# A change to a kernel

A Trainium2 kernel in raw Bass. Each change is traced through the code before it is run; then its result is given, and at the end why.

## The inputs

From the reference program:

~~~python
kernel_name = 'mk_adaln_d1_jaxref_r2_6effe8'
~~~

The reference program's inputs, by name, type and shape:

~~~text
L0_attn_x: float32 [4, 2048, 512]
L0_attn_W_qkv: float32 [512, 1536]
L0_attn_b_qkv: float32 [1536]
L0_attn_W_proj: float32 [512, 512]
L0_attn_b_proj: float32 [512]
L0_ffn_attn_mask: bool [2048, 2048]
L0_ffn_Wg: float32 [512, 16]
L0_ffn_Wq: float32 [16, 512, 64]
L0_ffn_bq: float32 [16, 64]
L0_ffn_Wkv: float32 [16, 512, 128]
L0_ffn_bkv: float32 [16, 128]
L0_ffn_Wo: float32 [16, 64, 512]
L0_ffn_bo: float32 [512]
L0_ffn_ln_g: float32 [512]
L0_ffn_ln_b: float32 [512]
L0_c: float32 [4, 512]
L0_wmod: float32 [512, 3072]
~~~

## The kernel

This version passes the check below. Parts that the changes do not touch are left out, as marked.

~~~python
from contextlib import ExitStack
import concourse.bass as bass
from concourse import mybir
ALU = mybir.AluOpType
ACT = mybir.ActivationFunctionType
AX = mybir.AxisListType
F32 = mybir.dt.float32
F16 = mybir.dt.float16
BF16 = mybir.dt.bfloat16
P = 128
EPS = 1e-5
W_SCALE = 64.0
M_SCALE = 256.0
MASKED = -1e30
def wait_value(count):
    return max(count, 0) if isinstance(count, int) else count
def adaln_block_kernel(nc, x, w_qkv, b_qkv, w_proj, b_proj, ln_g, ln_b, c, w_mod, b_cols, rope, out):
    B, T, C = x.shape
    N_QKV = w_qkv.shape[1]
    HS = 32
    H = C // HS
    HG = P // HS
    NG = H // HG
    KC = C // P
    NT = T // P
    QC = 512
    TPC = QC // P
    NC_ = T // QC
    GW = HG * 3 * HS
    R = 3 * HS
    RM = R + 2
    SCALE = float(HS) ** -0.5
    STEPS = [(cq, kt) for cq in range(NC_) for kt in range(TPC * (cq + 1))]
    UNITS = [(qt, kc) for qt in range(NT) for kc in range(qt // TPC + 1)]
    NS = len(STEPS)
    assert len(UNITS) == NS
    PAIRS = [s for s, (cq, kt) in enumerate(STEPS) if kt < TPC * cq and kt % 2 == 0]
    NP = len(PAIRS)
    LEAVE = {cq: max(i for i, (q, _) in enumerate(STEPS) if q == cq) + 1 for cq in range(NC_ - 1)}
    LEAVE[NC_ - 1] = -1
    FAST = {"leave": 0, 0: 1, 1: 1, 2: 2, 3: 2, "norm": 2, "high": 3, "low": 4, "store": 5}
    LATE = {0: 2, 1: 2, 2: 3, 3: 3, "norm": 3, "high": 4, "low": 4, "store": 5}
    SLOW = {"leave": 0, 0: 1, 1: 2, 2: 3, 3: 4, "norm": 4, "high": 5, "low": 6, "store": 7}
    def leaving(s, stage, own):
        for cq, at in LEAVE.items():
            steps = LATE if cq == NC_ - 1 else FAST if own else SLOW
            if stage in steps and at + steps[stage] == s:
                return cq
        return None
    T0 = (NT - NT // 3 - 1) // 2
    HEAD_AT = {6 + 2 * k: k for k in range(NT)}
    OWN_AT = {start + 2 * k: TPC * cq + k for cq, start in enumerate((12, 20, 31)) for k in range(TPC)}
    FIRST_TAIL = 2
    def tail_at(g, first, last):
        if first:
            return {}
        if g < 2:
            return {s: g * T0 + k for k, s in enumerate((2, 8, 16, 24, 30))}
        if g == (2 if last else 3):
            return {s: 2 * T0 + k for k, s in enumerate((2, 8, 14, 20, 26, 30))}
        return {}
    def head_at(g, last):
        return HEAD_AT if g == 2 and not last else {}
    def own_at(g, last):
        return OWN_AT if g == NG - 1 and last else {}
    def product_load(s, tail, head):
        def width(s):
            cq, kt = STEPS[s]
            return (TPC - max(kt - TPC * cq, 0)) / TPC
        load = 4 * width(s)
        if s > 0:
            load += 4.2 * width(s - 1)
            if STEPS[s - 1][1] >= TPC * STEPS[s - 1][0]:
                load += 4.2 * width(s - 1)
        return load + 4.2 * (s - 3 in PAIRS) + 6 * (s in tail) + 2 * (s in head)
    def vector_load(s, tail, head):
        load = 2.4 * sum(leaving(s, part, False) is not None for part in range(TPC))
        load += sum(c * (s - at in tail) for at, c in ((0, 1.7), (2, 2.2), (4, 4), (6, 2.2), (8, 4)))
        return load + 2.2 * (s + 2 in head)
    def unit_plan(tail, head):
        fits = lambda r: [min(5, max(0, r * product_load(s, tail, head) - vector_load(s, tail, head))) for s in range(NS)]
        r = 0.0
        while sum(fits(r)) < NS * HG:
            r += 0.01
        plan, k, done = [], 0, 0.0
        for room in fits(r):
            done += room
            upto = min(NS * HG, k + 5, int(done + 0.5))
            plan.append([(i // HG, i % HG) for i in range(k, upto)])
            k = upto
        assert k == NS * HG
        return plan
    ot_d = nc.dram_tensor("attn_out_T", (B, P, NG, 2, T), F16, kind="Internal").ap()
    mod_d = nc.dram_tensor("modulation", (B, 8, C), F32, kind="Internal").ap()
    w16_d = nc.dram_tensor("w_qkv_halves", (P, 2, KC, N_QKV), F16, kind="Internal").ap()
    with ExitStack() as ctx:
        def sb(name, shape, dt):
            return ctx.enter_context(nc.sbuf_tensor(name, shape, dt))
        def sem(name):
            return ctx.enter_context(nc.semaphore(name))
        hT = sb("hT", [P, 2, KC, T], F16)
        wg = sb("wg", [P, 2, KC, GW], F16)
        wp16 = sb("wp16", [P, 2, KC, C], F16)
        qk = sb("qk", [P, 2, 2, HG, T], F16)
        v32 = sb("v32", [P, 2, NT, HG * HS], F32)
        prob = sb("prob", [P, 3, 2, 2, QC], F32)
        psum2 = sb("psum2", [P, 2, 2, QC], F32)
        bc = sb("bc", [P, 6, C], F32)
        bv = sb("bv", [P, HG * HS], F32)
        bqk = sb("bqk", [P, NG * 2], F32)
        turn = sb("turn", [P, 2, 2, QC], F32)
        xs = sb("xs", [P, 2, C], F32)
        wk = sb("wk", [P, 2, C], F32)
        x1 = sb("x1", [P, 2, C], F32)
        otin = sb("otin", [P, 2, NG, 2, 2 * P], F16)
        xr = sb("xr", [P, 2, QC], F32)
        xw = sb("xw", [P, 2, QC], F32)
        half = sb("half", [P, 2, 2, QC], F16)
        osum = sb("osum", [P, QC], F32)
        dsum = sb("dsum", [P, QC], F32)
        ot16 = sb("ot16", [P, 2, QC], F16)
        mpart = sb("mpart", [P, HG, NT, NC_], F32)
        nmax = sb("nmax", [P, HG * NT], F32)
        nm16 = sb("nm16", [P, 2, HG * NT], F16)
        mrow = sb("mrow", [P, P], F16)
        ident = sb("ident", [P, P], F32)
        ident16 = sb("ident16", [P, P], F16)
        identb = sb("identb", [P, P], BF16)
        mask_qk = sb("mask_qk", [P, P], BF16)
# ... lines 130 to 133 left out
        colmod = sb("colmod", [P, 2, KC], F32)
        stats = sb("stats", [P, 2, 6], F32)
        mv = sb("mv", [P, 2, 2], F32)
        mv2 = sb("mv2", [P, 2, 2], F32)
        rstd = sb("rstd", [P, 2, 1], F32)
        rstd2 = sb("rstd2", [P, 2, 1], F32)
        vare = sb("vare", [P, 2, 1], F32)
        shift = sb("shift", [P, 2, 1], F32)
        neg_half = sb("neg_half", [P, 1], F32)
        neg_one = sb("neg_one", [P, 1], F32)
        eps_t = sb("eps_t", [P, 1], F32)
        stage_w = hT[:].rearrange("p a k t -> p (a k t)").bitcast(F32)
        stage_wqkv = stage_w[:, 0:KC * N_QKV].rearrange("p (k n) -> p k n", k=KC)
        stage_wproj = stage_w[:, KC * N_QKV:KC * (N_QKV + C)].rearrange("p (k n) -> p k n", k=KC)
        stage_wmod = qk[:].rearrange("p a b h t -> p (a b h t)").bitcast(F32)[:, 0:KC * 6 * C].rearrange(
            "p (k n) -> p k n", k=KC)
        stage_w16 = prob[:].rearrange("p a b h q -> p (a b h q)").bitcast(F16).rearrange(
            "p (a k n) -> p a k n", a=2, k=KC)
        rows = qk[:].rearrange("p a b h t -> p (a b h t)").bitcast(F32)[0:B, KC * 6 * C:(KC * 6 + 8) * C].rearrange(
            "p (m n) -> p m n", n=C)
        prow = v32[:].rearrange("p a t n -> p (a t n)")[0:B, 0:5 * C].rearrange("p (m n) -> p m n", n=C)
        end_x = psum2[:].rearrange("p a h q -> p (a h) q")
        end_wk, end_x1 = (prob[:].rearrange("p a b h q -> p (a b h) q")[:, TPC * i:TPC * (i + 1), :] for i in range(2))
        def tail_buffers(b, t):
            if isinstance(b, int) and b == B - 1 and t >= NT - TPC:
                i = t - (NT - TPC)
                return end_x[:, i, :], end_wk[:, i, :], end_x1[:, i, :]
            return xs[:, t % 2, :], wk[:, t % 2, :], x1[:, t % 2, :]
        NBK = 3
        ps_scores = [ctx.enter_context(nc.psum_tensor(f"ps_scores{i}", [P, QC], F32)) for i in range(NBK)]
        ps_out = ctx.enter_context(nc.psum_tensor("ps_out", [P, QC], F32))
        ps_den = ctx.enter_context(nc.psum_tensor("ps_den", [P, QC], F32))
        ring = [ctx.enter_context(nc.psum_tensor(f"ring{i}", [P, QC], F32)) for i in range(NBK)]
        mod_banks = ps_scores + [ps_out, ps_den, ring[2]]
        c_ld, w_ld, wm_ld, row_ld, rope_ld = (sem(n) for n in ("c_ld", "w_ld", "wm_ld", "row_ld", "rope_ld"))
        w_hi, wqkv_split, wproj_split, w_st = (sem(n) for n in ("w_hi", "wqkv_split", "wproj_split", "w_st"))
        consts, silu_e, silu_done, mod_mm, mod_row, mod_st, scale_rows = (
            sem(n) for n in ("consts", "silu_e", "silu_done", "mod_mm", "mod_row", "mod_st", "scale_rows"))
        turn_done, turn_free = sem("turn_done"), sem("turn_free")
        col_ld, bc_ld, ot_dma = (sem(n) for n in ("col_ld", "bc_ld", "ot_dma"))
        x_ld, ot_ld, out_dma = ([sem(f"{n}{i}") for i in range(2)] for n in ("x_ld", "ot_ld", "out_dma"))
        wg_ld = sem("wg_ld")
        head_stat, head_rstd, head_norm, head_scaled, head_hi, head_done = (
            sem(n) for n in ("head_stat", "head_rstd", "head_norm", "head_scaled", "head_hi", "head_done"))
        qk_mm, v_mm, x_evac, v_evac, turned, hi_done, lo_done = (
            sem(n) for n in ("qk_mm", "v_mm", "x_evac", "v_evac", "turned", "hi_done", "lo_done"))
        turn_ld = [sem(f"turn_ld{i}") for i in range(2)]
        stack_dma = [sem(f"stack_dma{i}") for i in range(2)]
        ring_full, ring_free = sem("ring_full"), sem("ring_free")
        max_split, max_turned, max_rows, max_dma = (
            sem(n) for n in ("max_split", "max_turned", "max_rows", "max_dma"))
        scores_done, exp_done, prob_used, pair_sum, pair_used = (
            sem(n) for n in ("scores_done", "exp_done", "prob_used", "pair_sum", "pair_used"))
        sums_left, recip_done, out_normed, out_hi, out_split, end_split = (
            sem(n) for n in ("sums_left", "recip_done", "out_normed", "out_hi", "out_split", "end_split"))
        tail_x_bias, tail_x1_sum, tail_stats1, tail_rstd1, tail_x1_shift, tail_stats2, tail_rstd2, tail_done = (
            sem(n) for n in ("tail_x_bias", "tail_x1_sum", "tail_stats1", "tail_rstd1", "tail_x1_shift",
                             "tail_stats2", "tail_rstd2", "tail_done"))
        def job_base(b):
            return NT // 2 if isinstance(b, int) and b == 0 else NT * b
        freed_by = ["dve"] * (NS * HG)
        for b in range(B):
            for g in range(NG):
                last = b == B - 1
                tail, head, own = tail_at(g, b == 0, last), head_at(g, last), own_at(g, last)
                plan = unit_plan(tail, head)
                for s in range(NS):
                    freed_by += ["dve"] * (0 if last and g == NG - 1 else len(plan[s]))
                    freed_by += ["dve"] * ((s in tail) + (s in own)) + ["act"] * (s in head)
        freed_by += ["dve"] * TPC
# ... lines 204 to 209 left out
        def job(G, c, kind):
            return 2 * (NC_ * G + c) + kind
        def batches(body):
            n = NS * HG
            for b in range(B):
                n = body(b, b == 0, b == B - 1, n)
            return n
        block = ctx.enter_context(nc.Block())
        @block.sync
        def _(sp):
            def load_x(b, t, to=None):
                if not isinstance(b, int):
                    sp.wait_ge(mod_st, 32)
                sp.dma_start(xs[:, t % 2, :] if to is None else to, x[b, t * P:(t + 1) * P, :]).then_inc(x_ld[t % 2], 16)
            def load_columns(b):
                with nc.allow_non_contiguous_dma(reason="a batch's columns of the modulation, 1024 words"):
                    for i in range(2):
                        sp.dma_start(colmod[:, i, :], mod_d[b, i, :].rearrange("(k p) -> p k", p=P)).then_inc(col_ld, 16)
            def load_group(g):
                sp.dma_start(wg[:].rearrange("p a k n -> p (a k) n"), w16_d[:, :, :, g * GW:(g + 1) * GW].rearrange(
                    "p a k n -> p (a k) n")).then_inc(wg_ld, 16)
                sp.dma_start(bv[:], b_qkv[g * GW + 2 * P:(g + 1) * GW].rearrange("(a n) -> a n", a=1).to_broadcast(
                    [P, P])).then_inc(wg_ld, 16)
# ... lines 233 to 247 left out
            sp.wait_ge(mod_st, 16)
            load_columns(0)
            for t in range(2, NT):
                sp.wait_ge(head_norm, t - 1)
                load_x(0, t)
                if t == 3:
                    sp.wait_ge(w_st, 16)
                    load_group(0)
                    sp.wait_ge(mod_row, 2)
                    sp.dma_start(mod_d[:, 2:8, :], rows[:, 2:8, :]).then_inc(mod_st, 16)
            sp.wait_ge(mod_st, 32)
            def load_turn(S):
                if S >= 2:
                    sp.wait_ge(turned, 2 * (S - 1))
                c = S % NC_
                sp.dma_start(turn[:, S % 2], rope[:, :, c * QC:(c + 1) * QC]).then_inc(turn_ld[S % 2], 16)
            def stack_halves(G, c, kind):
                j = job(G, c, kind)
                sp.wait_ge(lo_done, j + 1)
                for r, a in enumerate((0, 0, 1) if kind == 0 else (0, 1, 0)):
                    sp.dma_start(qk[r * HS:(r + 1) * HS, G % 2, kind, :, c * QC:(c + 1) * QC],
                                 half[:, kind, a, :]).then_inc(stack_dma[kind], 16)
            def qkv(G, before, row_load, tail_load):
                for c in range(NC_):
                    if c > 0:
                        stack_halves(G, c - 1, 1)
                    if G < NG * B - 1 or c < NC_ - 1:
                        load_turn(NC_ * G + c + 1)
                    if c == 0 and before is not None:
                        maxima_rows(before, before % 2)
                    if c == 0:
                        row_load()
                    stack_halves(G, c, 0)
                    if c == 2:
                        tail_load()
                stack_halves(G, NC_ - 1, 1)
            def maxima_rows(G, par):
                sp.wait_ge(max_rows, G + 1)
                for i in range(2):
                    sp.dma_start(qk[R + i:R + i + 1, par, 0, :, :].rearrange("p h (t q) -> p (h t) q", q=P),
                                 mrow[i * HG * NT:(i + 1) * HG * NT, :]).then_inc(max_dma, 16)
            def rows_load(b):
                sp.wait_ge(tail_done, wait_value(NT * b))
                sp.wait_ge(mod_st, 32)
                sp.dma_start(bc[:], mod_d[b, 2:8, :].rearrange("(a m) n -> a m n", a=1).to_broadcast(
                    [P, 6, C])).then_inc(bc_ld, 16)
            def tail_loads(b, t, xs_use, count):
                Z = NT * b + t
                if t % TPC == 0:
                    cq = t // TPC
                    sp.wait_ge(ot_dma, 16 * (NG * NC_ * (b + 1) - NC_ + cq + 1))
                if t % 2 == 0:
                    if t >= 4:
                        sp.wait_ge(tail_stats1, Z - 2)
                    sp.wait_ge(mod_st, 32)
                    sp.dma_start(otin[:, t // 2 % 2], ot_d[b, :, :, :, t * P:(t + 2) * P]).then_inc(ot_ld[t // 2 % 2], 16)
                sp.wait_ge(xs_use, count)
                load_x(b, t)
            def store_out(b, t):
                sp.wait_ge(tail_done, NT * b + t + 1)
                sp.wait_ge(mod_st, 32)
                sp.dma_start(out[b, t * P:(t + 1) * P, :], tail_buffers(b, t)[2]).then_inc(out_dma[t % 2], 16)
            def end_attention(t):
                sp.wait_ge(tail_stats1, NT * (B - 1) + t - 2)
                sp.dma_start(otin[:, t // 2 % 2, 0:NG - 1], ot_d[B - 1, :, 0:NG - 1, :, t * P:(t + 2) * P]).then_inc(
                    ot_ld[t // 2 % 2], 16)
            def body(b, first, last, n):
                for g in range(NG):
                    tail, head, own = tail_at(g, first, last), head_at(g, last), own_at(g, last)
                    def row_load():
                        if 0 in tail.values():
                            rows_load(b - 1)
                    def tail_load(at):
                        if at in tail:
                            t = tail[at]
                            Z = NT * (b - 1) + t
                            if t < 2 or (t < 2 * T0 + 2 and t >= 2 * T0 and not last):
                                tail_loads(b - 1, t, head_norm, NT * (b + 1 + (t > 1)))
                            else:
                                tail_loads(b - 1, t, tail_done, Z - 1)
                    if last and g == NG - 1:
                        maxima_rows(NG * b + g, g % 2)
                    else:
                        qkv(NG * b + g + 1, NG * b + g, row_load, lambda: tail_load(FIRST_TAIL))
                    if not (last and g >= NG - 2):
                        sp.wait_ge(v_evac, NC_ * (NG * b + g + 2))
                        load_group((g + 2) % NG)
                    for s in range(NS):
                        cq = leaving(s, "store", bool(own))
                        if cq == NC_ - 1 and g == 0 and not first:
# ... lines 338 to 348 left out
                        if s - 2 in own:
                            store_out(b, own[s - 2])
                        if own and s == NS - 2:
                            sp.wait_ge(pair_used, NP * (NG * B - 1))
                            sp.wait_ge(tail_x_bias, NT * B - TPC)
                            for t in range(NT - TPC, NT):
# ... lines 355 to 365 left out
            def store_ot(b, g, cq):
                sp.wait_ge(out_split, NC_ * (NG * b + g) + cq + 1)
                sp.wait_ge(mod_st, 32)
                sp.dma_start(ot_d[b, :, g, :, cq * QC:(cq + 1) * QC], ot16[:]).then_inc(ot_dma, 16)
            load_turn(0)
            qkv(0, None, lambda: None, lambda: None)
# ... lines 372 to 379 left out
        def _(pool):
# ... lines 381 to 398 left out
            def inv_std(dst, src):
                pool.tensor_tensor(vare[:, 0, :], src[:, 1:2], eps_t[:], ALU.add)
                pool.drain()
                return pool.tensor_tensor(dst, vare[:, 0, :], neg_half[:], ALU.pow)
            def head_tile(b, t):
                pool.wait_ge(head_stat, NT * b + t + 1)
                inverse = inv_std(rstd[:, t % 2, :], mv[:, t % 2, :])
                if b == 0:
                    inverse.then_inc(head_rstd, 1)
                else:
                    pool.tensor_tensor(shift[:, t % 2, :], mv[:, t % 2, 0:1], neg_one[:], ALU.mult)
                    pool.drain()
                    pool.tensor_tensor(shift[:, t % 2, :], shift[:, t % 2, :], rstd[:, t % 2, :], ALU.mult).then_inc(
                        head_rstd, 1)
            def head_low(b, t):
                pool.wait_ge(head_hi, NT * b + t + 1)
                pool.tensor_tensor(hT[:, 1, :, t * P:(t + 1) * P], x1[:, t % 2, :].rearrange("p (k q) -> p k q", k=KC),
                                   hT[:, 0, :, t * P:(t + 1) * P], ALU.subtract).then_inc(head_done, 1)
            def add_pair(G, j):
                s = PAIRS[j]
                for p in range(2):
                    pool.wait_ge(exp_done, HG * (NS * G + s + 1) + 2 * p + 2)
                    pool.wait_ge(pair_used, wait_value(NP * G + j))
                    pool.tensor_tensor(psum2[:, p, 0], prob[:, s % 3, p, 0], prob[:, (s + 1) % 3, p, 0], ALU.add)
                    pool.tensor_tensor(psum2[:, p, 1], prob[:, s % 3, p, 1], prob[:, (s + 1) % 3, p, 1],
                                       ALU.add).then_inc(pair_sum, 1)
            def out_norm(G, cq):
                pool.wait_ge(recip_done, TPC * (NC_ * G + cq + 1))
                pool.tensor_tensor(osum[:], osum[:], dsum[:], ALU.mult).then_inc(out_normed, 1)
            def out_low(G, cq):
                pool.wait_ge(out_hi, NC_ * G + cq + 1)
                pool.tensor_tensor(ot16[:, 1, :], osum[:], ot16[:, 0, :],
                                   ALU.subtract).then_inc(out_split, 1)
            def tail_x(b, t, job):
                if t == 0:
                    pool.wait_ge(bc_ld, 16 * (b + 1))
                x_, _, _ = tail_buffers(b, t)
                pool.wait_ge(x_ld[t % 2], 16 * (job + 1))
                pool.tensor_tensor(x_, x_, bc[:, 1, :], ALU.add).then_inc(tail_x_bias, 1)
            def tail_stage(b, t, stage, use, job):
                Z = NT * b + t
# ... lines 440 to 451 left out
            def tail_inverse1(b, t):
                pool.wait_ge(tail_stats1, NT * b + t + 1)
                inv_std(rstd[:, t % 2, :], mv[:, t % 2, :]).then_inc(tail_rstd1, 1)
                x_, _, x1_ = tail_buffers(b, t)
                pool.tensor_tensor(x_, x1_, bc[:, 5, :], ALU.add).then_inc(tail_x1_shift, 1)
            def tail_inverse2(b, t):
                pool.drain()
                pool.wait_ge(tail_stats2, NT * b + t + 1)
                inv_std(rstd2[:, t % 2, :], mv2[:, t % 2, :]).then_inc(tail_rstd2, 1)
# ... lines 461 to 470 left out
            def body(b, first, last, n):
                jobs = job_base(b)
                for g in range(NG):
                    G = NG * b + g
                    nxt = not (last and g == NG - 1)
                    pool.drain()
                    tail, head, own = tail_at(g, first, last), head_at(g, last), own_at(g, last)
                    plan = unit_plan(tail, head)
                    uses = {}
                    for s in range(NS):
                        if nxt:
                            n += len(plan[s])
                        if s in tail:
                            uses[tail[s]] = n
                        n += (s in tail) + (s in head) + (s in own)
                        if s - 1 in PAIRS and nxt:
                            add_pair(G, PAIRS.index(s - 1))
                        for stage in (0, 1, 3):
                            if s - 2 * stage in tail:
                                t = tail[s - 2 * stage]
                                job = jobs + t // 2 + (NT // 2 if t >= 2 * T0 and not last else 0)
                                tail_stage(b - 1, t, stage, uses[t], job)
                        if s in own:
# ... lines 494 to 504 left out
                        for stage, out_stage in (("norm", out_norm), ("low", out_low)):
                            cq = leaving(s, stage, bool(own))
                            if cq is not None and not (cq == NC_ - 1 and g == 0 and first):
                                out_stage(G - (cq == NC_ - 1), cq)
                return n
            batches(body)
            for t in range(NT - TPC, NT):
# ... lines 512 to 519 left out
        def _(act):
# ... lines 521 to 527 left out
            for t in range(NT):
# ... lines 529 to 531 left out
                for k in range(KC):
                    scaled = act.activation(x1[:, t % 2, k * P:(k + 1) * P], ring[t % NBK][:, k * P:(k + 1) * P],
                                            ACT.Identity, bias=colmod[:, 0, k:k + 1], scale=colmod[:, 1, k:k + 1])
                scaled.then_inc(turn_free, 1)
                act.drain()
                act.copy(hT[:, 0, :, t * P:(t + 1) * P],
                         x1[:, t % 2, :].rearrange("p (k q) -> p k q", k=KC)).then_inc(head_hi, 1)
            def leave_qk(G, g, c, kind):
                j = job(G, c, kind)
                act.wait_ge(qk_mm, j + 1)
                act.wait_ge(lo_done, wait_value(j - 1))
                bias = bqk[:, 2 * g + kind:2 * g + kind + 1]
                for lo in (0, P // 2):
                    hi = P // 2 - lo
                    act.activation(xw[lo:lo + P // 2, j % 2, :], ps_scores[kind][hi:hi + P // 2, :], ACT.Identity,
                                   bias=bias[hi:hi + P // 2, :], scale=1.0 / W_SCALE)
                act.activation(xr[:, j % 2, :], ps_scores[kind][:, :], ACT.Identity, bias=bias,
                               scale=1.0 / W_SCALE).then_inc(x_evac, 1)
            def high(G, c, kind):
                j = job(G, c, kind)
                act.wait_ge(turned, j + 1)
                act.wait_ge(stack_dma[kind], 48 * (NC_ * G + c))
                act.copy(half[:, kind, 0, :], xr[:, j % 2, :]).then_inc(hi_done, 1)
            def qkv(G, g, before):
                for c in range(NC_):
                    leave_qk(G, g, c, 0)
                    leave_qk(G, g, c, 1)
                    if c == 0 and before is not None:
                        maxima(before)
                    if c < NC_ - 1:
                        for kind in range(2):
                            high(G, c, kind)
            def maxima(G):
                act.wait_ge(max_turned, G + 1)
                act.wait_ge(max_dma, 32 * G)
                act.copy(mrow[:], ring[0][:, 0:P // 2].bitcast(F16)).then_inc(max_rows, 1)
            act.wait_ge(rope_ld, 16)
            qkv(0, 0, None)
            for kind in range(2):
                high(0, NC_ - 1, kind)
            def body(b, first, last, n):
                for g in range(NG):
                    G = NG * b + g
                    nxt = not (last and g == NG - 1)
                    if nxt:
                        qkv(G + 1, (g + 1) % NG, G)
                    else:
                        maxima(G)
                    tail, head, own = tail_at(g, b == 0, last), head_at(g, last), own_at(g, last)
                    plan = unit_plan(tail, head)
                    turns = {}
                    for s, (cq, kt) in enumerate(STEPS):
                        w = QC - P * max(kt - TPC * cq, 0)
                        S = NS * G + s
                        n += (len(plan[s]) if nxt else 0) + (s in tail) + (s in own)
                        if s in head:
                            turns[s] = n
                            n += 1
                        for h in range(HG):
                            p = h // 2
                            act.wait_ge(scores_done, HG * S + h + 1)
                            act.wait_ge(prob_used, wait_value(S - 2 if s >= 3 else NS * G))
                            if s < 3:
                                act.wait_ge(pair_sum, wait_value(2 * NP * G))
                            elif nxt and (s - 3 in PAIRS or s - 4 in PAIRS):
                                j = PAIRS.index(s - 3 if s - 3 in PAIRS else s - 4)
                                act.wait_ge(pair_sum, 2 * (NP * G + j) + p + 1)
                            act.activation(prob[:, s % 3, p, h % 2, 0:w], ps_scores[(HG * s + h) % NBK][:, 0:w], ACT.Exp,
                                           scale=SCALE).then_inc(exp_done, 1)
                            if s == 0 and h % 2 == 1 and nxt:
                                high(G + 1, NC_ - 1, h // 2)
                            if h == 0 and s - 1 in head:
                                head_evac(b + 1, head[s - 1], turns[s - 1])
                            if h == 2 and s + 1 in head:
                                head_normed(b + 1, head[s + 1])
                        if s - 1 in head:
                            head_high(b + 1, head[s - 1])
                        out = leaving(s, "leave", bool(own))
                        if out is not None:
                            leave(G, out)
                        out = leaving(s, "high", bool(own))
                        if out is not None and not (out == NC_ - 1 and g == 0 and first):
                            out_high(G - (out == NC_ - 1), out)
                    leave(G, NC_ - 1)
                return n
            def head_normed(b, t):
                act.wait_ge(head_rstd, NT * b + t + 1)
                if t == 0 and b > 1:
                    act.wait_ge(tail_done, NT * (b - 2) + 2 * T0)
                act.activation(wk[:, t % 2, :], xs[:, t % 2, :], ACT.Identity, bias=shift[:, t % 2, :],
                               scale=rstd[:, t % 2, :]).then_inc(head_norm, 1)
            def head_evac(b, t, use):
                if t == 0:
                    act.wait_ge(col_ld, 32 * (b + 1))
                    for i in range(2):
                        act.wait_ge(out_dma[i], wait_value(16 * (NT // 2 * (b - 2) + T0)))
                act.wait_ge(head_done, NT * b + t - 1)
                act.wait_ge(ring_full, use + 1)
                for k in range(KC):
                    scaled = act.activation(x1[:, t % 2, k * P:(k + 1) * P], ring[use % NBK][:, k * P:(k + 1) * P],
                                            ACT.Identity, bias=colmod[:, 0, k:k + 1], scale=colmod[:, 1, k:k + 1])
                scaled.then_inc(turn_free, 1)
                act.drain().then_inc(head_scaled, 1)
            def head_high(b, t):
                act.copy(hT[:, 0, :, t * P:(t + 1) * P],
                         x1[:, t % 2, :].rearrange("p (k q) -> p k q", k=KC)).then_inc(head_hi, 1)
            def leave(G, cq):
                last_step = NS * G + max(i for i, (q, _) in enumerate(STEPS) if q == cq)
                act.wait_ge(prob_used, last_step + 1)
                act.wait_ge(out_split, wait_value(NC_ * G + cq))
                act.copy(dsum[:], ps_den[:])
                act.copy(osum[:], ps_out[:]).then_inc(sums_left, 1)
            def out_high(G, cq):
                act.wait_ge(out_normed, NC_ * G + cq + 1)
                act.wait_ge(ot_dma, wait_value(16 * (NC_ * G + cq)))
                act.copy(ot16[:, 0, :], osum[:]).then_inc(out_hi, 1)
            batches(body)
        @block.vector
        def _(dve):
            def head_stats(b, t, job):
                dve.wait_ge(x_ld[t % 2], 16 * (job + 1))
                dve.wait_ge(head_rstd, wait_value(NT * b + t - 1))
                dve.bn_stats(stats[:, t % 2, :], xs[:, t % 2, :])
                dve.drain()
                dve.bn_aggr(mv[:, t % 2, :], stats[:, t % 2, :]).then_inc(head_stat, 1)
            def head_normed(b, t):
                dve.wait_ge(head_rstd, NT * b + t + 1)
                dve.tensor_scalar(wk[:, t % 2, :], xs[:, t % 2, :], mv[:, t % 2, 0:1], rstd[:, t % 2, :],
                                  ALU.subtract, ALU.mult).then_inc(head_norm, 1)
            dve.wait_ge(silu_e, 1)
            dve.tensor_scalar(eT[:], eT[:], 1.0, None, ALU.add)
# ... lines 663 to 667 left out
            for i, (st, dst, done) in enumerate(((stage_wqkv, stage_w16, wqkv_split), (stage_wproj, wp16, wproj_split))):
                dve.wait_ge(w_hi, i + 1)
                dve.scalar_tensor_tensor(dst[:, 1], st, W_SCALE, dst[:, 0], ALU.mult, ALU.subtract).then_inc(done, 1)
            for t in range(2):
                head_stats(0, t, 0)
                head_normed(0, t)
            dve.wait_ge(row_ld, 48)
            for j in range(6):
# ... lines 676 to 686 left out
                elif j == 4:
                    dve.tensor_scalar(rows[:, 4, :], src, 1.0, None, ALU.add)
                else:
                    dve.tensor_copy(gate, src)
                    dve.drain()
# ... lines 692 to 699 left out
                    if j == 2:
                        dve.tensor_scalar(rows[:, 2, :], gate, 1.0 / W_SCALE, None, ALU.mult)
                        dve.tensor_tensor(rows[:, 3, :], gate, prow[:, 0, :], ALU.mult)
                    else:
                        dve.tensor_tensor(rows[:, 6, :], gate, prow[:, 1, :], ALU.mult)
                        dve.tensor_tensor(rows[:, 7, :], gate, prow[:, 2, :], ALU.mult)
                    dve.drain()
            dve.drain().then_inc(mod_row, 1)
            dve.memset(mpart[:], -3e38)
            dve.drain()
            def turned_parts(G, c, kind):
                j = job(G, c, kind)
                S = NC_ * G + c
                dve.wait_ge(turn_ld[S % 2], 16 * (S // 2 + 1))
                dve.wait_ge(x_evac, j + 1)
                dve.tensor_tensor(xw[:, j % 2, :], xw[:, j % 2, :], turn[:, S % 2, 1, :], ALU.mult)
                dve.tensor_tensor(xr[:, j % 2, :], xr[:, j % 2, :], turn[:, S % 2, 0, :], ALU.mult)
                dve.drain()
            def turned_sum(G, c, kind):
                j = job(G, c, kind)
                dve.tensor_tensor(xr[:, j % 2, :], xr[:, j % 2, :], xw[:, j % 2, :], ALU.add).then_inc(turned, 1)
            def low(G, c, kind):
                j = job(G, c, kind)
                dve.wait_ge(hi_done, j + 1)
                dve.tensor_tensor(half[:, kind, 1, :], xr[:, j % 2, :], half[:, kind, 0, :], ALU.subtract).then_inc(lo_done, 1)
            def leave_v(G, c):
                dve.wait_ge(v_mm, NC_ * G + c + 1)
                bias = bv[:].rearrange("p (o n) -> p o n", o=1).to_broadcast([P, TPC, P])
                dve.scalar_tensor_tensor(v32[:, G % 2, TPC * c:TPC * (c + 1), :],
                                         ps_scores[2][:].rearrange("p (t n) -> p t n", t=TPC), 1.0 / W_SCALE, bias,
                                         ALU.mult, ALU.add).then_inc(v_evac, 1)
            def qkv(G):
                for c in range(NC_):
                    turned_parts(G, c, 0)
                    turned_sum(G, c, 0)
                    if c == NC_ - 1:
                        leave_v(G, c)
                    turned_parts(G, c, 1)
                    turned_sum(G, c, 1)
                    if c < NC_ - 1:
                        leave_v(G, c)
                        for kind in range(2):
                            low(G, c, kind)
            def unit_max(h, u, use):
                qt, kc = UNITS[u]
                w = min(QC, P * (qt + 1) - QC * kc)
                dve.wait_ge(ring_full, use + 1)
                dve.tensor_reduce(mpart[:, h, qt, kc:kc + 1], ring[use % NBK][:, 0:w], AX.X, ALU.max).then_inc(ring_free, 1)
            def maxima(G):
                dve.drain()
                dve.wait_ge(max_turned, wait_value(G))
                dve.tensor_reduce(nmax[:], mpart[:].rearrange("p h t k -> p (h t) k"), AX.X, ALU.max, negate=True)
                dve.drain()
                dve.tensor_scalar(nm16[:, 0, :], nmax[:], 1.0 / M_SCALE, None, ALU.mult)
                dve.drain()
                dve.scalar_tensor_tensor(nm16[:, 1, :], nmax[:], 1.0 / M_SCALE, nm16[:, 0, :], ALU.mult,
                                         ALU.subtract).then_inc(max_split, 1)
            def out_reciprocal(G, cq, part):
                dve.wait_ge(sums_left, NC_ * G + cq + 1)
                cols = slice(part * P, (part + 1) * P)
                dve.reciprocal(dsum[:, cols], dsum[:, cols]).then_inc(recip_done, 1)
            def out_parts(G, g, s, parts, first, own):
                for part in parts:
                    cq = leaving(s, part, own)
                    if cq is not None and not (cq == NC_ - 1 and g == 0 and first):
                        out_reciprocal(G - (cq == NC_ - 1), cq, part)
            def tail_product(b, t, use):
                dve.wait_ge(ring_full, use + 1)
                if t >= 2:
                    dve.wait_ge(tail_done, NT * b + t - 1)
                if t in (2 * T0, 2 * T0 + 1) and b < B - 2:
                    dve.wait_ge(head_scaled, NT * (b + 2))
                dve.tensor_tensor(wk[:, t % 2, :], ring[use % NBK][:, :], bc[:, 0, :], ALU.mult).then_inc(ring_free, 1)
            def tail_stage(b, t, stage):
                Z = NT * b + t
# ... lines 775 to 780 left out
                elif stage == 2:
                    dve.wait_ge(tail_rstd1, Z + 1)
                    dve.scalar_tensor_tensor(wk[:, i, :], x1[:, i, :], mv[:, i, 0:1], bc[:, 2, :], ALU.subtract, ALU.mult)
                elif stage == 3:
                    dve.drain()
                    dve.bn_stats(stats[:, i, :], wk[:, i, :])
                    dve.drain()
                    dve.bn_aggr(mv2[:, i, :], stats[:, i, :]).then_inc(tail_stats2, 1)
                else:
                    dve.wait_ge(tail_rstd2, Z + 1)
                    dve.scalar_tensor_tensor(wk[:, i, :], wk[:, i, :], mv2[:, i, 0:1], bc[:, 4, :], ALU.subtract, ALU.mult)
            def tail_second_row(b, t, stage):
                i = t % 2
                dve.drain()
                if stage == 2:
                    dve.scalar_tensor_tensor(wk[:, i, :], wk[:, i, :], rstd[:, i, :], bc[:, 3, :], ALU.mult, ALU.add)
                else:
                    dve.wait_ge(tail_x1_shift, NT * b + t + 1)
                    dve.scalar_tensor_tensor(x1[:, i, :], wk[:, i, :], rstd2[:, i, :], xs[:, i, :], ALU.mult,
                                             ALU.add).then_inc(tail_done, 1)
            def tail_first(b, t, use):
                x_, wk_, x1_ = tail_buffers(b, t)
                Z = NT * b + t
# ... lines 804 to 815 left out
            def tail_second(b, t):
                _, wk_, x1_ = tail_buffers(b, t)
                i = t % 2
                dve.wait_ge(tail_rstd1, NT * b + t + 1)
                dve.scalar_tensor_tensor(wk_, x1_, mv[:, i, 0:1], bc[:, 2, :], ALU.subtract, ALU.mult)
                dve.drain()
                dve.scalar_tensor_tensor(wk_, wk_, rstd[:, i, :], bc[:, 3, :], ALU.mult, ALU.add)
                dve.drain()
                dve.bn_stats(stats[:, i, :], wk_)
                dve.drain()
                dve.bn_aggr(mv2[:, i, :], stats[:, i, :]).then_inc(tail_stats2, 1)
            def tail_third(b, t):
                x_, wk_, x1_ = tail_buffers(b, t)
                i = t % 2
                dve.wait_ge(tail_rstd2, NT * b + t + 1)
                dve.wait_ge(tail_x1_shift, NT * b + t + 1)
                dve.scalar_tensor_tensor(wk_, wk_, mv2[:, i, 0:1], bc[:, 4, :], ALU.subtract, ALU.mult)
                dve.drain()
                dve.scalar_tensor_tensor(x1_, wk_, rstd2[:, i, :], x_, ALU.mult, ALU.add).then_inc(tail_done, 1)
# ... lines 835 to 845 left out
            def body(b, first, last, n):
                jobs = job_base(b)
                for g in range(NG):
                    G = NG * b + g
# ... lines 850 to 854 left out
                    for s in range(NS):
# ... lines 856 to 891 left out
                        n += s in head
                    if nxt:
                        maxima(G + 1)
                return n
            n = batches(body)
            dve.wait_ge(sums_left, NC_ * NG * B)
            dve.wait_ge(ot_dma, 16 * (NC_ * NG * B - 1))
            for part in range(TPC):
# ... lines 900 to 905 left out
                dve.drain()
                dve.tensor_tensor(ot16[:, 1, cols], osum[:, cols], ot16[:, 0, cols], ALU.subtract).then_inc(end_split, 1)
            for t in range(NT - TPC, NT + 2):
                if t < NT:
# ... lines 910 to 916 left out
        def _(pe):
# ... lines 918 to 925 left out
            def bank_free(use):
                if use >= NBK and freed_by[use - NBK] == "dve":
                    pe.wait_ge(ring_free, freed[use - NBK])
                elif use >= NBK:
                    pe.wait_ge(turn_free, NT + freed[use - NBK])
            def head_turn(b, t, use):
                pe.wait_ge(head_norm, NT * b + t + 1)
                bank_free(use)
                for k in range(KC):
                    mm = pe.transpose(ring[use % NBK][:, k * P:(k + 1) * P], wk[:, t % 2, k * P:(k + 1) * P], ident[:])
                mm.then_inc(ring_full, 1)
            def turn_maxima(G):
                pe.wait_ge(max_split, G + 1)
                pe.transpose(ring[0][:, 0:P // 2].bitcast(F16), nm16[:].rearrange("p a n -> p (a n)"),
                             ident16[:]).then_inc(max_turned, 1)
            def qkv(G, before):
                pe.wait_ge(wg_ld, 32 * (G + 1))
                for c in range(NC_):
                    for kind in range(2):
                        qk_job(G, c, kind)
                    if c == 0 and before is not None:
                        turn_maxima(before)
                    v_job(G, c)
            def qk_job(G, c, kind):
                if c > 0:
                    pe.wait_ge(x_evac, job(G, c - 1, kind) + 1)
                i = 0
                for a, w in ((0, 0), (0, 1), (1, 0)):
                    for k in range(KC):
                        mm = pe.matmul(ps_scores[kind][:, :], wg[:, w, k, kind * P:(kind + 1) * P],
                                       hT[:, a, k, c * QC:(c + 1) * QC], start=(i == 0), stop=(i == 3 * KC - 1))
                        i += 1
                mm.then_inc(qk_mm, 1)
            def v_job(G, c):
                if c > 0:
                    pe.wait_ge(v_evac, NC_ * G + c)
                for t in range(TPC * c, TPC * (c + 1)):
                    i = 0
                    for a, w in ((0, 0), (0, 1), (1, 0)):
                        for k in range(KC):
                            mm = pe.matmul(ps_scores[2][:, (t % TPC) * P:(t % TPC + 1) * P], hT[:, a, k, t * P:(t + 1) * P],
                                           wg[:, w, k, 2 * P:3 * P], start=(i == 0), stop=(i == 3 * KC - 1))
                            i += 1
                mm.then_inc(v_mm, 1)
            def unit_scores(G, h, u, use):
                qt, kc = UNITS[u]
                w = min(QC, P * (qt + 1) - QC * kc)
                diag = kc == qt // TPC
                if kc == 0 and h == 0 and qt % TPC == 0:
                    for kind in range(2):
                        pe.wait_ge(stack_dma[kind], 48 * (NC_ * G + qt // TPC + 1))
                bank_free(use)
                mm = pe.matmul(ring[use % NBK][:, 0:w], qk[0:R, G % 2, 0, h, qt * P:(qt + 1) * P],
                               qk[0:R, G % 2, 1, h, kc * QC:kc * QC + w], start=True, stop=not diag)
                if diag:
                    mm = pe.matmul(ring[use % NBK][:, w - P:w], identb[:], mask_qk[:], start=False, stop=True)
                mm.then_inc(ring_full, 1)
            def proj(b, t, use):
                if t == 0:
                    pe.wait_ge(wproj_split, 1)
                pe.wait_ge(ot_ld[t // 2 % 2], 16 * (NT // 4 * b + t // 4 + 1))
                bank_free(use)
                q = t % 2 * P
                i = 0
                for a, w in ((0, 0), (0, 1), (1, 0)):
                    for k in range(NG):
                        if k == NG - 1 and isinstance(b, int) and b == B - 1 and t >= NT - TPC:
                            pe.wait_ge(end_split, t - (NT - TPC) + 1)
                            qe = (t - (NT - TPC)) * P
                            att = ot16[:, a, qe:qe + P]
                        else:
                            att = otin[:, t // 2 % 2, k, a, q:q + P]
                        mm = pe.matmul(ring[use % NBK][:, :], att, wp16[:, w, k, :],
# ... lines 999 to 1001 left out
            def scores(G, par, s, h):
                cq, kt = STEPS[s]
                q0 = P * max(kt - TPC * cq, 0)
                w = QC - q0
                diag = kt >= TPC * cq
                k = HG * s + h
                pe.wait_ge(exp_done, wait_value(HG * NS * G + (k - NBK + 1 if k >= NBK else 0)))
                mm = pe.matmul(ps_scores[k % NBK][:, 0:w], qk[0:RM, par, 1, h, kt * P:(kt + 1) * P],
                               qk[0:RM, par, 0, h, cq * QC + q0:(cq + 1) * QC], start=True, stop=not diag)
                if diag:
                    mm = pe.matmul(ps_scores[k % NBK][:, 0:P], identb[:], mask_kq[:], start=False, stop=True)
                mm.then_inc(scores_done, 1)
            def values(G, par, s, paired):
                cq, kt = STEPS[s]
                q0 = P * max(kt - TPC * cq, 0)
                if kt == 0:
                    pe.wait_ge(sums_left, wait_value(NC_ * G + cq))
                pe.wait_ge(exp_done, HG * (NS * G + s + 1))
                for h in range(HG):
                    mm = pe.matmul(ps_out[h * HS:(h + 1) * HS, q0:QC], v32[:, par, kt, h * HS:(h + 1) * HS],
                                   prob[:, s % 3, h // 2, h % 2, 0:QC - q0], start=kt == 0,
                                   stop=kt == TPC * (cq + 1) - 1)
                if kt < TPC * cq and paired:
                    mm.then_inc(prob_used, 1)
            def denominators(G, s, paired):
                cq, kt = STEPS[s]
                if s - 2 in PAIRS and paired:
                    j = PAIRS.index(s - 2)
                    for h in range(HG):
                        if h % 2 == 0:
                            pe.wait_ge(pair_sum, 2 * (NP * G + j) + h // 2 + 1)
                        mm = pe.matmul(ps_den[h * HS:(h + 1) * HS, :], ones[:], psum2[:, h // 2, h % 2, :],
                                       start=kt == 2, stop=False)
                    mm.then_inc(pair_used, 1)
                if kt >= TPC * cq or not paired:
                    q0 = P * max(kt - TPC * cq, 0)
                    for h in range(HG):
                        mm = pe.matmul(ps_den[h * HS:(h + 1) * HS, q0:QC], ones[:],
                                       prob[:, s % 3, h // 2, h % 2, 0:QC - q0], start=kt == 0,
                                       stop=kt == TPC * (cq + 1) - 1)
                    mm.then_inc(prob_used, 1)
            for t in range(NT):
                pe.wait_ge(head_norm, t + 1)
# ... lines 1045 to 1050 left out
            qkv(0, None)
            for u in range(NS):
                for h in range(HG):
                    unit_scores(0, h, u, HG * u + h)
            def body(b, first, last, n):
                for g in range(NG):
                    G = NG * b + g
                    par = g % 2
                    nxt = not (last and g == NG - 1)
                    if nxt:
                        if g == NG - 1:
                            pe.wait_ge(head_done, NT * (b + 2))
                        qkv(G + 1, G)
                    else:
                        turn_maxima(G)
                    pe.wait_ge(max_rows, G + 1)
# ... lines 1067 to 1099 left out
_INS = ["L0_attn_x", "L0_attn_W_qkv", "L0_attn_b_qkv", "L0_attn_W_proj", "L0_attn_b_proj", "L0_ffn_ln_g",
        "L0_ffn_ln_b", "L0_c", "L0_wmod"]
def rope_tables(T, HS, HG):
    import numpy as np
    pos = np.arange(T, dtype=np.float32)[:, None]
    i = np.arange(1, HS // 2 + 1, dtype=np.float32)[None]
    theta = np.float32(1.0) / np.float32(10000.0) ** (np.float32(2.0) * (i - np.float32(1.0)) / np.float32(HS))
    ang = (pos * theta).T
    cos, sin = (np.repeat(f(ang), HG, axis=0) for f in (np.cos, np.sin))
    return np.stack([np.concatenate([cos, cos]), np.concatenate([-sin, sin])], axis=1).astype(np.float32)
def by_kind(a, NG, HG, HS):
    import numpy as np
    lead = a.shape[:-1]
    heads = a.reshape(lead + (NG, HG, 3, HS)).swapaxes(-3, -2)
    turned = heads[..., 0:2, :, :].reshape(lead + (NG, 2, HG, HS // 2, 2))
    turned = np.moveaxis(turned, (-3, -2, -1), (-1, -2, -3)).reshape(lead + (NG, 2, HG * HS))
    plain = heads[..., 2:3, :, :].reshape(lead + (NG, 1, HG * HS))
    return np.concatenate([turned, plain], axis=-2).reshape(a.shape)
def kernel(**inputs):
# ... lines 1119 to 1130 left out
    for name, value in named:
        a = _np.ascontiguousarray(value)
        arrays[f"in_{name}_dram"] = a
        args.append(nc.dram_tensor(f"in_{name}_dram", a.shape, _mybir.dt.from_np(a.dtype), kind="ExternalInput").ap())
    out = nc.dram_tensor("out_0_dram", inputs["L0_attn_x"].shape, _mybir.dt.float32, kind="ExternalOutput").ap()
# ... lines 1136 to 1139 left out
~~~

## The check

Each version is built for the chip and then run in the instruction-level simulator with its race detector on. The run must end, and the outputs must be finite and agree with the reference within bounds. A version can fail by a data race, a semaphore race, a deadlock, NaN or inf, wrong values, a read of memory that it has not written, or a refusal by the build. The simulator fills memory that was never written with NaN and refuses most reads of bytes that still belong to an earlier tile.

## Change 1, to the kernel above

~~~diff
--- before.py
+++ after.py
@@ -154,6 +154,10 @@
         prow = v32[:].rearrange("p a t n -> p (a t n)")[0:B, 0:5 * C].rearrange("p (m n) -> p m n", n=C)
         end_x = psum2[:].rearrange("p a h q -> p (a h) q")
         end_wk, end_x1 = (prob[:].rearrange("p a b h q -> p (a b h) q")[:, TPC * i:TPC * (i + 1), :] for i in range(2))
+        spare_half = prob[:, 2].rearrange("p b h q -> p (b h q)").bitcast(F16)[:, 0:4 * QC].rearrange(
+            "p (k a q) -> p k a q", k=2, a=2)
+        def halves(c):
+            return spare_half if c % 2 == 0 else half
         def tail_buffers(b, t):
             if isinstance(b, int) and b == B - 1 and t >= NT - TPC:
                 i = t - (NT - TPC)
@@ -178,7 +182,7 @@
         qk_mm, v_mm, x_evac, v_evac, turned, hi_done, lo_done = (
             sem(n) for n in ("qk_mm", "v_mm", "x_evac", "v_evac", "turned", "hi_done", "lo_done"))
         turn_ld = [sem(f"turn_ld{i}") for i in range(2)]
-        stack_dma = [sem(f"stack_dma{i}") for i in range(2)]
+        stack_dma = [[sem(f"stack_dma{i}_{j}") for j in range(2)] for i in range(2)]
         ring_full, ring_free = sem("ring_full"), sem("ring_free")
         max_split, max_turned, max_rows, max_dma = (
             sem(n) for n in ("max_split", "max_turned", "max_rows", "max_dma"))
@@ -266,7 +270,7 @@
                 sp.wait_ge(lo_done, j + 1)
                 for r, a in enumerate((0, 0, 1) if kind == 0 else (0, 1, 0)):
                     sp.dma_start(qk[r * HS:(r + 1) * HS, G % 2, kind, :, c * QC:(c + 1) * QC],
-                                 half[:, kind, a, :]).then_inc(stack_dma[kind], 16)
+                                 halves(c)[:, kind, a, :]).then_inc(stack_dma[kind][c % 2], 16)
             def qkv(G, before, row_load, tail_load):
                 for c in range(NC_):
                     if c > 0:
@@ -550,8 +554,11 @@
             def high(G, c, kind):
                 j = job(G, c, kind)
                 act.wait_ge(turned, j + 1)
-                act.wait_ge(stack_dma[kind], 48 * (NC_ * G + c))
-                act.copy(half[:, kind, 0, :], xr[:, j % 2, :]).then_inc(hi_done, 1)
+                act.wait_ge(stack_dma[kind][c % 2], 48 * (NC_ // 2 * G + c // 2))
+                if c == 0:
+                    act.wait_ge(prob_used, wait_value(NS * (G - 1)))
+                    act.wait_ge(pair_sum, wait_value(2 * NP * (G - 1)))
+                act.copy(halves(c)[:, kind, 0, :], xr[:, j % 2, :]).then_inc(hi_done, 1)
             def qkv(G, g, before):
                 for c in range(NC_):
                     leave_qk(G, g, c, 0)
@@ -591,6 +598,9 @@
                             p = h // 2
                             act.wait_ge(scores_done, HG * S + h + 1)
                             act.wait_ge(prob_used, wait_value(S - 2 if s >= 3 else NS * G))
+                            if s == 2 and h == 0 and nxt:
+                                for kind in range(2):
+                                    act.wait_ge(stack_dma[kind][0], 48 * NC_ // 2 * (G + 2))
                             if s < 3:
                                 act.wait_ge(pair_sum, wait_value(2 * NP * G))
                             elif nxt and (s - 3 in PAIRS or s - 4 in PAIRS):
@@ -721,7 +731,7 @@
             def low(G, c, kind):
                 j = job(G, c, kind)
                 dve.wait_ge(hi_done, j + 1)
-                dve.tensor_tensor(half[:, kind, 1, :], xr[:, j % 2, :], half[:, kind, 0, :], ALU.subtract).then_inc(lo_done, 1)
+                dve.tensor_tensor(halves(c)[:, kind, 1, :], xr[:, j % 2, :], halves(c)[:, kind, 0, :], ALU.subtract).then_inc(lo_done, 1)
             def leave_v(G, c):
                 dve.wait_ge(v_mm, NC_ * G + c + 1)
                 bias = bv[:].rearrange("p (o n) -> p o n", o=1).to_broadcast([P, TPC, P])
@@ -973,7 +983,7 @@
                 diag = kc == qt // TPC
                 if kc == 0 and h == 0 and qt % TPC == 0:
                     for kind in range(2):
-                        pe.wait_ge(stack_dma[kind], 48 * (NC_ * G + qt // TPC + 1))
+                        pe.wait_ge(stack_dma[kind][qt // TPC % 2], 48 * (NC_ // 2 * G + qt // TPC // 2 + 1))
                 bank_free(use)
                 mm = pe.matmul(ring[use % NBK][:, 0:w], qk[0:R, G % 2, 0, h, qt * P:(qt + 1) * P],
                                qk[0:R, G % 2, 1, h, kc * QC:kc * QC + w], start=True, stop=not diag)
~~~

### Trace

1. The diff, in order.
- After `end_wk`: `spare_half`, an F16 view `[P, 2, 2, QC]` on the front of `prob[:, 2]`; `halves(c)` gives it for even c and `half` for odd c.
- Semaphores: `stack_dma` becomes `[kind][c % 2]`, two more than before.
- SP `stack_halves`: source `halves(c)[:, kind, a, :]`, increment on `stack_dma[kind][c % 2]`.
- ACT `high`: new threshold, two extra waits at c == 0, new destination.
- ACT step loop: a wait on `stack_dma[kind][0]` at s == 2, h == 0, when `nxt`.
- DVE `low`: new operand buffer.
- PE `unit_scores`: wait by parity.

2. Sizes. `OWN_AT` has three starts with the last query chunk finishing afterwards, and `tail_at` covers 5 + 5 + 6 = 16 tiles, so NT = 16, NC_ = 4, TPC = 4, NS = 4+8+12+16 = 40. `stage_w16` needs 2·KC·N_QKV halves inside prob's 24576 bytes, 12288 halves, which fits KC = 4, N_QKV = 1536. NG = 4. The PAIRS are the even kt below 4·cq: 2+4+6 = 12.

3. The view. `prob[:, 2]` flattens to 2·2·512 = 2048 F32 words, 4096 halves after the bitcast; the slice takes 4·512 = 2048, split k=2, a=2, q=512. That is exactly `prob[:, 2, 0, 0:2, :]`, the slot of heads 0 and 1 at steps s % 3 == 2. Per partition it is bytes 16384 to 20479 of prob, in bounds and aligned. ACT, DVE and DMA may all access SBUF. No space is added, and two semaphores do not threaten the 256 on the core, of which some are reserved.

4. Can the first write hit the staged weights? `stage_w16` covers all of prob, and its DMA to `w16_d` reads the region. `high(0, 0, 0)` waits `turned` ≥ 1; that follows `x_evac`, which follows `qk_mm`, which follows PE's `wg_ld` ≥ 32; `load_group(0)` is issued after `sp.wait_ge(w_st, 16)`. The Trainium skill's DMA page says the full increment means that all data landed, so the store has finished reading. The negative counts at G = 0 become 0 through `wait_value`. Closed by the `w_st` wait.

5. Thresholds in `high`. Each (G, c, kind) issues three DMAs of 16, so 48, and each parity gets two chunks per group: 96. Before (G, c) the same parity has had 2G + c//2 chunks. At G=0, c=0: 0. G=0, c=2: 48. G=1, c=1: 96. G=1, c=3: 144. These equal `48 * (NC_ // 2 * G + c // 2)`, so the old contents of the buffer have been read before the copy overwrites them.

6. Can a later chunk's increments meet an earlier wait? The c=2 DMAs need `lo_done`, which needs `hi_done`, which needs `high(G, 2)` past its wait for c=0's full 48. Likewise c=3 after c=1 and the next group's c=0 after c=2. So no two chunks are in flight on one semaphore. The three DMAs of one chunk share it, but the wait takes their whole sum. Closed by the wait in `high`.

7. PE's wait: `48 * (NC_ // 2 * G + qt // TPC // 2 + 1)` on parity `qt // TPC % 2`. For G=0: qt=0 gives index 0 at 48; qt=4 index 1 at 48; qt=8 index 0 at 96; qt=12 index 1 at 96. All are reachable and each names its own chunk. With the split, the count for c=2 no longer includes c=1; is an earlier key chunk read unseen? Units go in increasing qt, and PE has already waited at qt=4 for c=1. `scores` of G runs after all units of G were issued on PE, so all four chunks have been waited for.

8. Attention's old readers of slot 2. At the start of group G's body ACT runs `high(G+1, 0, kind)`, which waits `prob_used` ≥ 40·G and `pair_sum` ≥ 24·G. For G=1 that is 40 and 24: all of group 0's steps, including s=38, the last on slot 2. `values` increments for a paired step below the diagonal, `denominators` for a diagonal one, so one per step; for the former, Pool's reads of prob end with `pair_sum`, two per pair, 24 a group. Both kinds of reader are covered. The order between values and denominators of one step sits in left-out lines of PE's body, and the exps already lean on it.

9. Could those two waits hang? ACT's preceding `leave(G-1, NC_ - 1)` waits `prob_used` ≥ 40·G already. The last pair starts at s = 24+10 = 34; PE uses its sum at s = 36, ahead of the last steps, so `pair_sum` has reached 24·G by then. Neither wait needs anything ACT has yet to issue.

10. DVE's `low` writes `spare_half[:, kind, 1, :]`. It waits `hi_done`, incremented by the ACT copy behind the waits of step 8; ScalarE's queue is strict FIFO by the Trainium skill. For c=2 no new readers of prob arise, since ACT's exps for this group come later in its stream.

11. The reverse: the exp at s=2 overwrites the spare. The wait is `48 * NC_ // 2 * (G + 2)` = 96·(G+2): at G=0, 192, both even chunks of groups 0 and 1, the last one being (G+1, c=2). It stands before h=0's exp, the first writer of slot 2; s=0 and s=1 write slots 0 and 1. DVE's reads and writes of the spare precede `lo_done`, which precedes the DMA. The odd chunk c=3, copied at s=0, lies in `half`. In the last group there is no new qkv, and its own chunks were waited for one group earlier.

12. Does that wait close a cycle? SP issues `stack_halves(G+1, 2, 1)` behind `tail_load` in the c=2 trip. The earlier code had `high(G+1, 3, 1)` at s=0, h=3 wait for 48·(4(G+1)+3), the same DMA, two steps sooner. So the new wait asks for nothing new and asks later; at s=0 ACT now needs only c=1. The inputs of chunk 2 (`load_turn`, `turned`, `high(G+1, 2)`) precede the step loop.

13. Does the looser `high` drop an order others used? `xr` and `xw` are guarded by `lo_done` ≥ j-1 in `leave_qk`. The qk half being refilled was read by group G-1's scores, and ACT has passed `leave(G-1, 3)`, hence those scores, before `high(G+1, 0)`. `half` is now used only by odd c, with its own count.

14. Forecast. The riskiest access is the exp at s=2 into `prob[:, 2]` while stack DMAs may still read the spare; the wait at 96·(G+2) closes it. The opposite direction closes with `prob_used` and `pair_sum`. What remains open is any use of `stack_dma` in left-out lines. The version is expected to pass.

Verdict before the run: it passes the check (chance of passing: 88 in 100).

### Result

The version passed the check. It also gave the right result on a Trainium2 chip.

## Why change 1 passed

A near version failed with a semaphore race:

~~~text
SemaphoreRace: PE (I-25778) waits for semaphore $143 stack_dma0 >= 144, which can be met by SP (I-129) (incremented it to 112), SP (I-130) (incremented it to 128), SP (I-131) (incremented it to 144) and also by SP (I-139) (incremented it to 160), SP (I-140) (incremented it to 176), SP (I-141) (incremented it to 192): on hardware the wait may pass after either.
~~~

From that version to this one (the hunks that bear on the fault; one other is left out):

~~~diff
--- before.py
+++ after.py
@@ -183,5 +183,5 @@
             sem(n) for n in ("qk_mm", "v_mm", "x_evac", "v_evac", "turned", "hi_done", "lo_done"))
         turn_ld = [sem(f"turn_ld{i}") for i in range(2)]
-        stack_dma = [sem(f"stack_dma{i}") for i in range(2)]
+        stack_dma = [[sem(f"stack_dma{i}_{j}") for j in range(2)] for i in range(2)]
         ring_full, ring_free = sem("ring_full"), sem("ring_free")
         max_split, max_turned, max_rows, max_dma = (
@@ -271,5 +271,5 @@
                 for r, a in enumerate((0, 0, 1) if kind == 0 else (0, 1, 0)):
                     sp.dma_start(qk[r * HS:(r + 1) * HS, G % 2, kind, :, c * QC:(c + 1) * QC],
-                                 halves(c)[:, kind, a, :]).then_inc(stack_dma[kind], 16)
+                                 halves(c)[:, kind, a, :]).then_inc(stack_dma[kind][c % 2], 16)
             def qkv(G, before, row_load, tail_load):
                 for c in range(NC_):
@@ -555,5 +555,5 @@
                 j = job(G, c, kind)
                 act.wait_ge(turned, j + 1)
-                act.wait_ge(stack_dma[kind], wait_value(48 * (NC_ * G + c - 1)))
+                act.wait_ge(stack_dma[kind][c % 2], 48 * (NC_ // 2 * G + c // 2))
                 if c == 0:
                     act.wait_ge(prob_used, wait_value(NS * (G - 1)))
@@ -601,5 +601,5 @@
                             if s == 2 and h == 0 and nxt:
                                 for kind in range(2):
-                                    act.wait_ge(stack_dma[kind], 48 * (NC_ * (G + 1) + NC_ - 1))
+                                    act.wait_ge(stack_dma[kind][0], 48 * NC_ // 2 * (G + 2))
                             if s < 3:
                                 act.wait_ge(pair_sum, wait_value(2 * NP * G))
@@ -984,5 +984,5 @@
                 if kc == 0 and h == 0 and qt % TPC == 0:
                     for kind in range(2):
-                        pe.wait_ge(stack_dma[kind], 48 * (NC_ * G + qt // TPC + 1))
+                        pe.wait_ge(stack_dma[kind][qt // TPC % 2], 48 * (NC_ // 2 * G + qt // TPC // 2 + 1))
                 bank_free(use)
                 mm = pe.matmul(ring[use % NBK][:, 0:w], qk[0:R, G % 2, 0, h, qt * P:(qt + 1) * P],
~~~

The weak place is the second buffer. With `halves(c)` alternating, chunk c+1 can be stacked while chunk c's three DMAs are still in flight.

In the near version both chunks incremented one `stack_dma[kind]`, and `high` waited only for `48 * (NC_ * G + c - 1)`. For G=0, c=3 that is 96, the first two chunks, so nothing held c=3 back for c=2. PE's wait for c=2 is 48·3 = 144. The message shows it met by SP's increments to 112, 128, 144 (by the counts, likely c=2) and also by those to 160, 176, 192 (likely c=3).

The rule comes from the message, and the Trainium skill's DMA page agrees: two DMAs in flight on one semaphore can fill each other's count, so each in-flight slot needs its own unless the wait takes their whole sum.

Here the increment goes to `stack_dma[kind][c % 2]`. `act.wait_ge(stack_dma[kind][c % 2], 48 * (NC_ // 2 * G + c // 2))` holds a chunk until the previous chunk of its parity has fully landed. PE's wait for c=2 becomes 96 on parity 0. The next increments there belong to (G=1, c=0), whose `high` first waits for that same 96. The kernel before the change was protected by waiting for every earlier chunk, `48 * (NC_ * G + c)`.

The trace in hindsight. Step 6 decided it: chunks of one parity cannot overlap on their semaphore, because each passes `high`'s wait for the full previous count. Steps 5, 7 and 11 recount correctly: 0, 48, 96, 144; PE at 48, 48, 96, 96; 192 at s == 2 for G=0. Step 8 rested partly on left-out lines of PE's body for the order of values and denominators, and step 2 inferred NT = 16 from the tail schedule. Step 14's doubt, other uses of `stack_dma` in left-out lines, is settled for the check by the simulator pass. The right result on the chip is a separate observation of that run.

To carry over. When a second buffer lets two chunks' DMAs be in flight at once, check that each slot has its own semaphore and that a chunk's increments cannot start before the slot's previous full count has been waited for.
